# Second-expert phase: conditional ordering of the accumulating stores, per-row weight loads, and rescheduled table, first-weight and index work

A Trainium2 kernel in raw Bass, reviewed for correctness before it was run.

## The reference

~~~python
import numpy as np
import jax
import jax.numpy as jnp
def _softmax(x, axis=-1):
    return jax.nn.softmax(x, axis=axis)
def _gelu(x):
    return jax.nn.gelu(x, approximate=True)
def _silu(x):
    return jax.nn.silu(x)
def _sigmoid(x):
    return jax.nn.sigmoid(x)
def _layernorm(x, axis=-1, eps=1e-05):
    m = jnp.mean(x, axis=axis, keepdims=True)
    v = jnp.var(x, axis=axis, keepdims=True)
    return (x - m) / jnp.sqrt(v + eps)
def _scatter_add(tgt, idx, src, axis=0):
    return tgt.at[idx].add(src)
def _segment_sum(src, seg, n):
    return jax.ops.segment_sum(src, seg, n)
kernel_name = 'mk_xattn_ffn_d1_seqx_r4_61affb'
def setup_inputs(seed: int=0):
    np.random.seed(seed)
    _w = jnp.asarray
    def _rec_inputs():
        import jax
        import jax.numpy as jnp
        _rk = jax.random.key(seed)
        x = -0.000125 + 0.9999 * jax.random.normal(jax.random.fold_in(_rk, 1), (4, 512, 512), jnp.float32)
        _lenS = 512 - jax.random.randint(jax.random.fold_in(_rk, 7), (4,), 0, max(1, 512 // 4) + 1, jnp.int32)
        _lenS2 = 512 - jax.random.randint(jax.random.fold_in(_rk, 8), (4,), 0, max(1, 512 // 4) + 1, jnp.int32)
        itok_BxS_13_99985 = jax.random.randint(jax.random.fold_in(_rk, 11), (4, 512), 13, 99986, jnp.int32)
        _ctx_2048P = jax.random.normal(jax.random.fold_in(_rk, 12), (4, 16, 512), jnp.float32)
        _ctx_2048c = jax.random.dirichlet(jax.random.fold_in(_rk, 512), 0.3 * jnp.ones((16,), jnp.float32), (4, 512))
        _ctx_2048t = jnp.einsum('bsk,bkd->bsd', _ctx_2048c, _ctx_2048P)
        _ctx_2048t = _ctx_2048t * jax.lax.rsqrt(jnp.mean(jnp.square(_ctx_2048t)) + 1e-12) * 0.953939
        ctx_2048 = 6.82029e-06 + 0.0200006 * (_ctx_2048t + 0.3 * jax.random.normal(jax.random.fold_in(_rk, 612), (4, 512, 512), jnp.float32))
        return (x, itok_BxS_13_99985, ctx_2048)
    x, itok_BxS_13_99985, ctx_2048 = _rec_inputs()
    def _L0_xattn_setup():
        import jax, jax.numpy as jnp
        import numpy as np
        B, S, D = (4, 1024, 512)
        E = 4
        F = 2048 // E
        VOCAB = 25000
        key = jax.random.key(seed)
        k1, k2, k3, k4, k5 = jax.random.split(key, 5)
        hidden_states = jax.random.normal(k1, (B, S, D), dtype=jnp.float32)
        token_ids = jax.random.randint(k2, (B, S), 0, VOCAB, dtype=jnp.int64)
        Wg = jax.random.normal(k3, (E, F, D), dtype=jnp.float32) * 0.02
        Wu = jax.random.normal(k4, (E, F, D), dtype=jnp.float32) * 0.02
        Wd = jax.random.normal(k5, (E, D, F), dtype=jnp.float32) * 0.02
        return {'hidden_states': hidden_states, 'token_ids': token_ids, 'Wg': Wg, 'Wu': Wu, 'Wd': Wd}
    _L0_xattn_all = _L0_xattn_setup()
    _L0_xattn_in = {k: v for k, v in _L0_xattn_all.items() if k in ()}
    del _L0_xattn_all
    def _L0_ffn_setup():
        import jax, jax.numpy as jnp
        import numpy as np
        H = 512
        I = 256
        E = 32
        K = 4
        N_SHARED = 1
        EPS = 1e-06
        def _rmsnorm(x, w, eps=EPS):
            var = jnp.mean(jnp.square(x), axis=-1, keepdims=True)
            return x * jax.lax.rsqrt(var + eps) * w
        def _moe_core(x, gate_w, w13, w2):
            T = x.shape[0]
            N = T * K
            C = 2 * N // E
            logits = jnp.einsum('th,eh->te', x.astype(jnp.float32), gate_w.astype(jnp.float32))
            scores = jax.nn.softmax(logits, axis=-1)
            topk_w, topk_ids = jax.lax.top_k(scores, K)
            topk_w = topk_w / jnp.sum(topk_w, axis=-1, keepdims=True)
            flat_ids = topk_ids.reshape(-1)
            flat_w = topk_w.reshape(-1)
            order = jnp.argsort(flat_ids)
            sorted_eid = flat_ids[order]
            tok = order // K
            counts = jnp.zeros((E,), jnp.int32).at[flat_ids].add(1)
            starts = jnp.cumsum(counts) - counts
            pos = jnp.arange(N) - starts[sorted_eid]
            buf = jnp.zeros((E, C, x.shape[1]), x.dtype).at[sorted_eid, pos].set(x[tok], mode='drop')
            gu = jnp.einsum('ech,ehf->ecf', buf, w13)
            g, u = jnp.split(gu, 2, axis=-1)
            act = jax.nn.silu(g) * u
            eo = jnp.einsum('eci,eih->ech', act, w2)
            out_slots = eo[sorted_eid, pos]
            routed = jnp.zeros_like(x).at[tok].add(out_slots * flat_w[order][:, None])
            return routed
        key = jax.random.key(seed)
        ks = jax.random.split(key, 8)
        s = 1.0 / np.sqrt(H)
        si = 1.0 / np.sqrt(I)
        return {'hidden_states': jax.random.normal(ks[0], (1, 1024, H), jnp.float32), 'norm_w': jnp.ones((H,), jnp.float32), 'gate_w': jax.random.normal(ks[1], (E, H), jnp.float32) * s, 'w13': jax.random.normal(ks[2], (E, H, 2 * I), jnp.float32) * s, 'w2': jax.random.normal(ks[3], (E, I, H), jnp.float32) * si, 'shared_gate_w': jax.random.normal(ks[4], (H, I * N_SHARED), jnp.float32) * s, 'shared_up_w': jax.random.normal(ks[5], (H, I * N_SHARED), jnp.float32) * s, 'shared_down_w': jax.random.normal(ks[6], (I * N_SHARED, H), jnp.float32) * si}
    _L0_ffn_all = _L0_ffn_setup()
    _L0_ffn_in = {k: v for k, v in _L0_ffn_all.items() if k in ('norm_w', 'gate_w', 'w13', 'w2', 'shared_gate_w', 'shared_up_w', 'shared_down_w')}
    del _L0_ffn_all
    return {'x': x, 'itok_BxS_13_99985': itok_BxS_13_99985, 'ctx_2048': ctx_2048, 'L0_ffn_norm_w': _L0_ffn_in['norm_w'], 'L0_ffn_gate_w': _L0_ffn_in['gate_w'], 'L0_ffn_w13': _L0_ffn_in['w13'], 'L0_ffn_w2': _L0_ffn_in['w2'], 'L0_ffn_shared_gate_w': _L0_ffn_in['shared_gate_w'], 'L0_ffn_shared_up_w': _L0_ffn_in['shared_up_w'], 'L0_ffn_shared_down_w': _L0_ffn_in['shared_down_w']}
def reference(x, itok_BxS_13_99985, ctx_2048, L0_ffn_norm_w, L0_ffn_gate_w, L0_ffn_w13, L0_ffn_w2, L0_ffn_shared_gate_w, L0_ffn_shared_up_w, L0_ffn_shared_down_w):
    import jax
    import jax.numpy as jnp
    def _L0_xattn_ref(hidden_states, token_ids, Wg, Wu, Wd):
        import jax, jax.numpy as jnp
        import numpy as np
        B, S, D = (4, 1024, 512)
        E = 4
        F = 2048 // E
        VOCAB = 25000
        tokens_per_expert = VOCAB // E
        tid = jnp.clip(token_ids, 0, VOCAB - 1)
        expert_ids = jnp.minimum(tid // tokens_per_expert, E - 1)
        out = jnp.zeros_like(hidden_states)
        for e in range(E):
            g = jax.nn.silu(jnp.einsum('bsd,fd->bsf', hidden_states, Wg[e]))
            u = jnp.einsum('bsd,fd->bsf', hidden_states, Wu[e])
            y = jnp.einsum('bsf,df->bsd', g * u, Wd[e])
            out = jnp.where((expert_ids == e)[..., None], y, out)
        return out
    def _L0_ffn_ref(hidden_states, norm_w, gate_w, w13, w2, shared_gate_w, shared_up_w, shared_down_w):
        import jax, jax.numpy as jnp
        import numpy as np
        H = 512
        I = 256
        E = 32
        K = 4
        N_SHARED = 1
        EPS = 1e-06
        def _rmsnorm(x, w, eps=EPS):
            var = jnp.mean(jnp.square(x), axis=-1, keepdims=True)
            return x * jax.lax.rsqrt(var + eps) * w
        def _moe_core(x, gate_w, w13, w2):
            T = x.shape[0]
            N = T * K
            C = 2 * N // E
            logits = jnp.einsum('th,eh->te', x.astype(jnp.float32), gate_w.astype(jnp.float32))
            scores = jax.nn.softmax(logits, axis=-1)
            topk_w, topk_ids = jax.lax.top_k(scores, K)
            topk_w = topk_w / jnp.sum(topk_w, axis=-1, keepdims=True)
            flat_ids = topk_ids.reshape(-1)
            flat_w = topk_w.reshape(-1)
            order = jnp.argsort(flat_ids)
            sorted_eid = flat_ids[order]
            tok = order // K
            counts = jnp.zeros((E,), jnp.int32).at[flat_ids].add(1)
            starts = jnp.cumsum(counts) - counts
            pos = jnp.arange(N) - starts[sorted_eid]
            buf = jnp.zeros((E, C, x.shape[1]), x.dtype).at[sorted_eid, pos].set(x[tok], mode='drop')
            gu = jnp.einsum('ech,ehf->ecf', buf, w13)
            g, u = jnp.split(gu, 2, axis=-1)
            act = jax.nn.silu(g) * u
            eo = jnp.einsum('eci,eih->ech', act, w2)
            out_slots = eo[sorted_eid, pos]
            routed = jnp.zeros_like(x).at[tok].add(out_slots * flat_w[order][:, None])
            return routed
        B, S, Hd = hidden_states.shape
        residual = hidden_states
        h = _rmsnorm(hidden_states, norm_w)
        x = h.reshape(-1, Hd)
        routed = _moe_core(x, gate_w, w13, w2)
        shared = jax.nn.silu(x @ shared_gate_w) * (x @ shared_up_w) @ shared_down_w
        out = residual + (routed + shared).reshape(B, S, Hd)
        return out
    x = x + _L0_xattn_ref(_layernorm(x, axis=-1), itok_BxS_13_99985, ctx_2048, ctx_2048, ctx_2048)
    x = x + _L0_ffn_ref(_layernorm(x, axis=-1), L0_ffn_norm_w, L0_ffn_gate_w, L0_ffn_w13, L0_ffn_w2, L0_ffn_shared_gate_w, L0_ffn_shared_up_w, L0_ffn_shared_down_w)
    return x
_drawn_inputs = setup_inputs
def setup_inputs(seed=0):
    import zlib
    import numpy as np
    out = dict(_drawn_inputs(seed))
    spreads = {'L0_ffn_norm_w': (1.0, 0.2)}
    factors = {}
    for name, (base, spread) in spreads.items():
        noise = np.random.default_rng([zlib.crc32(name.encode()), seed]).standard_normal(out[name].shape)
        drawn = base * np.exp(spread * noise) if base else spread * noise
        out[name] = jnp.asarray(drawn.astype(out[name].dtype))
    for name, factor in factors.items():
        out[name] = (out[name] * factor).astype(out[name].dtype)
    return out
~~~

## The kernel before

This version passed the check below.

Parts that the change does not touch are left out, as marked.

~~~python
from contextlib import ExitStack
import concourse.bass as bass
from concourse import mybir
F32 = mybir.dt.float32
F32R = mybir.dt.float32r
BF16 = mybir.dt.bfloat16
I32 = mybir.dt.int32
U32 = mybir.dt.uint32
ALU = mybir.AluOpType
ACT = mybir.ActivationFunctionType
AX = mybir.AxisListType
P = 128
D = 512
C = D // P
TOKENS = 2048
G = TOKENS // P
E1 = 4
VOCAB = 25000
PER_EXPERT = VOCAB // E1
E2 = 32
K = 4
INNER = 256
CI = INNER // P
CAP = 2 * TOKENS * K // E2
MAX1 = 20
MAX2 = 96
MIN_PAIRS = 8
BACK1 = 7
RING = 4
SMALL = 2 * P
LARGE = 2 * P + P // 2
MIN_TURNS = E2 // 2
MAX_TURNS = E2
STEP_PAIRS1 = MAX1 // 2 + 1
PAD = P
LN_EPS = 1e-5
RMS_EPS = 1e-6
WHOLE = 1.5 * 2 ** 23
BELOW_HALF = 0.5 - 0.5 / P
W_SETS = 3
HL = C + CI
GROUPS = G // RING - 1
WARM = 24
TILES = ((0, 1), (2, 3, 4))
WIDTH = (SMALL, LARGE)
ROWS_OF = (P, P, P, P, P // 2)
BLOCK = (0, 0, 1, 1, 1)
# ... lines 48 to 121 left out
def expert_of(eng, table, b, turn):
    return eng.value_load(table[0:1, 0, bass.ds(turn + b * MAX_TURNS, 1)], min_val=0, max_val=E2 - 1)
def columns_of(eng, table, b, turn):
    v = eng.value_load(table[0:1, 1, bass.ds(turn + b * MAX_TURNS, 1)], min_val=0, max_val=P ** 3 - 1)
    return [v % P, (v // P) % P, v // (P * P)][0:len(TILES[b])]
# ... lines 127 to 142 left out
def semaphores(nc, stack, prefix, names):
    return {n: stack.enter_context(nc.semaphore(prefix + n)) for n in names}
# ... lines 145 to 151 left out
def build(nc, m):
    with ExitStack() as top:
        m.sb = lambda name, shape, dt, stack: stack.enter_context(nc.sbuf_tensor(name, shape, dt))
        tensors(nc, m, top)
        m.s = {n: top.enter_context(nc.semaphore(n)) for n in (
# ... lines 157 to 172 left out
def context(nc, m):
    with ExitStack() as st:
        def sb(name, shape, dt=F32):
            return m.sb(name, shape, dt, st)
        def ps(name, shape):
            return st.enter_context(nc.psum_tensor(name, shape, F32))
# ... lines 179 to 184 left out
        KEPT = 8
# ... lines 186 to 209 left out
        SHARED = 8
        STATIC = 12
# ... lines 212 to 221 left out
        M = sb("M1", [P, G, E1], BF16)
# ... lines 223 to 226 left out
        HOT = P + 2 * MAX1
# ... lines 228 to 236 left out
        def slot(t):
            return t.n if isinstance(t.n, int) and t.n < RING else t.par
        def last(t):
            return t.off >= -2
        def final(t):
# ... lines 242 to 247 left out
        def landed(eng, t):
            eng.wait_ge(gx[slot(t)], 16 if isinstance(t.n, int) and t.n < RING else 16 * t.half)
        def in_front(n):
            if not isinstance(n, int) or n > RING - 1:
# ... lines 252 to 256 left out
        def _(sp):
# ... lines 258 to 268 left out
            sp.wait_ge(m.s["consts"], 2)
            sp.dma_start(m.out[TOKENS:TOKENS + PAD, :], zeros).then_inc(m.s["zero_pad"], 16)
            sp.wait_ge(m.s["zero_pad"], 16)
            sp.wait_ge(m.s["early"], 1)
# ... lines 273 to 289 left out
        def _(pool):
# ... lines 291 to 307 left out
            nc.gpsimd.iota(m.pad_row[:], pattern=[[0, 1]], base=TOKENS + 1, channel_multiplier=1,
                           allow_small_or_imprecise_dtypes=True).then_inc(m.s["consts"], 1)
            nc.gpsimd.iota(m.part_id[:], pattern=[[0, 1]], base=0, channel_multiplier=1,
                           allow_small_or_imprecise_dtypes=True)
# ... lines 312 to 320 left out
            def pairs():
                pool.wait_ge(m.s["listed"], 2)
                return number_of_pairs(pool, m.tab1[0:1, 1, 0:1], MAX1)
            def emit(part, t):
                if part == "gather" and isinstance(t.n, int) and t.n < RING:
                    pool.wait_ge(m.s["listed"], 1)
                    for n in in_front(t.n):
                        pool.indirect_dma_start(xg[:, n], None, m.x, bass.IndirectOffsetOnAxis(ap=m.gather1[:, n:n + 1], axis=0)
                                                ).then_inc(gx[n], 16)
                elif part == "gather":
# ... lines 331 to 339 left out
                    m.carry(pool)
                    pool.indirect_dma_start(xg[:, t.par], None, m.x, bass.IndirectOffsetOnAxis(ap=rows, axis=0)).then_inc(gx[t.par], 16)
                elif part == "rstd1":
                    pool.wait_ge(s["mv1"], t.n + 1)
# ... lines 344 to 363 left out
                elif part == "scatter":
# ... lines 365 to 381 left out
                    pool.indirect_dma_start(m.hb_dram, bass.IndirectOffsetOnAxis(ap=sidx[:, room(t):room(t) + 1], axis=0),
                                            hb[:, room(t)].rearrange("p a n -> p (a n)"), None,
                                            bounds_check=TOKENS - 1, oob_is_err=False).then_inc(hbs[room(t)], 16)
            pipeline(pool, pairs, [("rstd1", 2), ("scatter", 9), ("rstd2", 7), ("gather", 0)], emit)
        @block.tensor
        def _(pe):
# ... lines 388 to 405 left out
            mm.then_inc(m.s["spread_row"], 1)
            pe.wait_ge(m.s["listed"], 2)
            pairs = number_of_pairs(pe, m.tab1[0:1, 1, 0:1], MAX1)
            expert = {}
# ... lines 410 to 444 left out
        def _(act):
# ... lines 446 to 455 left out
            high(3)
            act.wait_ge(m.s["listed"], 2)
            pairs = number_of_pairs(act, m.tab1[0:1, 1, 0:1], MAX1)
            def emit(part, t):
# ... lines 460 to 503 left out
        def _(dve):
# ... lines 505 to 535 left out
            ins = dve.scalar_tensor_tensor(out=sel[:, 2, :], in0=sel[:, 1, :], scalar=WHOLE, in1=sel[:, 0, :], op0=ALU.subtract, op1=ALU.subtract)
            def column(ap, n):
                return ap.rearrange("p (g o) -> p g o", o=1).to_broadcast([P, ap.shape[1], n])
            dve.tensor_tensor(hot[:, :, P + MAX1:], iota_tiles[:].rearrange("p (o n) -> p o n", o=1).to_broadcast([P, G, MAX1]),
                              column(sel[:, 1, :], MAX1), ALU.is_equal).then_inc(m.s["columns"], 1)
            k(ins)
            for i in range(G):
# ... lines 543 to 551 left out
            k(dve.tensor_tensor(tabf[:, 2, :], tabf[:, 1, :], ps_list[:, MAX1:], ALU.add))
            dve.tensor_scalar(m.gather1[:], tabf[:, 2, :], float(TOKENS - 1), None, ALU.min).then_inc(m.s["listed"], 1)
            dve.tensor_copy(m.scatter1[:], tabf[:, 2, :])
            k(dve.tensor_tensor(cmp[:], m.iota_row[0:1, 0:MAX1 + 1].rearrange("p (n o) -> p n o", o=1).to_broadcast([1, MAX1 + 1, E1]),
# ... lines 556 to 561 left out
            k(dve.tensor_copy(m.tab1[:, 1, 0:1], tbf[:, 1, 0:1]))
            dve.tensor_scalar(m.tab1[:, 1, 0:1], m.tab1[:, 1, 0:1], 1, None, ALU.logical_shift_right).then_inc(m.s["listed"], 1)
            dve.wait_ge(m.s["listed"], 2)
            pairs = number_of_pairs(dve, m.tab1[0:1, 1, 0:1], MAX1)
            def front_stats(n):
# ... lines 567 to 571 left out
            def emit(part, t):
# ... lines 573 to 615 left out
                elif part == "index":
                    if moving(t.n):
                        dve.wait_ge(gx[t.par], 16 * (t.half - 1))
                        m.carry(dve)
                        dve.tensor_copy(gidx[:, t.par:t.par + 1], m.gather1[:, bass.ds(t.n, 1)]).then_inc(s["gi"], 1)
                elif part == "rows":
                    emptied(dve, t)
                    m.carry(dve)
                    dve.tensor_copy(sidx[:, room(t):room(t) + 1], m.scatter1[:, bass.ds(t.n, 1)]).then_inc(s["si"], 1)
                elif part == "a":
                    dve.wait_ge(s["sil"], t.n + 1)
# ... lines 627 to 635 left out
                elif part == "x1":
# ... lines 637 to 650 left out
                    dve.scalar_tensor_tensor(out=rs2[:, t.par, 0:2], in0=slope[:], scalar=mv[:, 1, t.par, 1:2], in1=offset[:],
                                             op0=ALU.mult, op1=ALU.add).then_inc(s["var2"], 1)
                elif part == "hn" and final(t):
                    return
                elif part == "hn":
                    dve.wait_ge(s["x2"], t.n + 1)
                    if isinstance(t.n, int) and t.n == 0:
                        dve.wait_ge(m.s["norm_loaded"], 16)
                    emptied(dve, t)
# ... lines 660 to 663 left out
def hots_of(i):
    done = lambda n: min(G, (3 * n) // 2)
    return range(done(i - 2), done(i - 1)) if i >= 2 else range(0)
def shared_routing_and_experts(nc, m):
    with ExitStack() as st:
        def sb(name, shape, dt=F32):
            return m.sb(name, shape, dt, st)
        def ps(name, shape):
            return st.enter_context(nc.psum_tensor(name, shape, F32))
        s = semaphores(nc, st, "s_", (
            "base", "t1", "t1hi", "t1lo", "logits", "lrow", "back", "shifted", "exp", "top",
            "marked", "counted", "ranked", "g1", "sil", "a", "t2", "t2hi", "t2lo", "g2", "y", "sum0", "sum1", "sum2", "sum3", "sum4", "chain", "lent0", "lent1", "lent2", "lent3", "lent4", "lent5", "pchain",
            "tile_col", "tile_row", "hot", "table", "slots", "last_row", "selected", "hot_rows", "raw0_a", "raw0_b", "raw0_c", "raw1_a", "raw1_b", "raw1_c"))
        gx, raw, sums = [m.s[f"rows{i}"] for i in range(RING)], [{"rows_" + x: s[f"raw{i}_{x}"] for x in "abc"} for i in range(2)], [s[f"sum{i}"] for i in range(5)]
        LOAN = HL * D // (2 * C * P)
        PIECES = HL // 2
        TILED = 12
        TABLED = 9
        SPARE = 6
        EARLY = 5
        with ExitStack() as lent:
            spare_tiles = m.sb("spare_tiles", [P, SPARE, D], F32, lent)
        hot = sb("r_hot", [P, 2 * K, P + 3 * MAX2], F32R)
        both, xg = m.both, m.tokens
        lraw = both[0:E2, RING * D:RING * D + 4 * P].rearrange("p (b n) -> p b n", b=2)
        tmp = both[:, 0:2 * D].rearrange("p (k g e) -> p k g e", k=2, g=G)
        a = both[:, 4 * D:5 * D].rearrange("p (b n) -> p b n", b=2)
        softmax = sb("r_softmax", [P, 8 * E2])
        logits, prob = (softmax[:, i * 4 * E2:(i + 1) * 4 * E2].rearrange("p (a b e) -> p a b e", a=2, b=2) for i in range(2))
        xth = sb("s_xth", [P, G // 2 - LOAN, 2, C, P], F32R)
        xtl = sb("s_xtl", [P, G // 2 - LOAN, 2, C, P], F32R)
        ath = sb("s_ath", [P, 2, CI, P], F32R)
        atl = sb("s_atl", [P, 2, CI, P], F32R)
# ... lines 697 to 701 left out
        M = sb("r_m", [P, G, E2], BF16)
# ... lines 703 to 721 left out
        LATE = G - 2
# ... lines 723 to 741 left out
        ROWS = {"rows_a": slice(0, 2), "rows_b": slice(2, 4), "rows_c": slice(4, 6)}
# ... lines 743 to 756 left out
        def place(i):
            if 2 * RING <= i < 2 * RING + SPARE:
                return spare_tiles[:, i - 2 * RING], s[f"lent{i - 2 * RING}"], 16
            n = i if i < 2 * RING else i - SPARE
            return xg[:, n % RING], gx[n % RING], 16 * (n // RING + 1)
        def before(i):
            return i - RING if i < 2 * RING else i - RING - SPARE
        def halves(q):
            if q >= LOAN:
                return xth[:, q - LOAN], xtl[:, q - LOAN]
            part = slice(q * 2 * C * P, (q + 1) * 2 * C * P)
            return [w[:, W_SETS - 1].rearrange("p r n -> p (r n)")[:, part].rearrange("p (j c n) -> p j c n", j=2, c=C)
                    for w in (m.wh, m.wl)]
        def y_slot(i):
            return i % 2 if i < G - 3 else i - (G - 3) + 2
        def y_bank(i):
            return ps_rank if i == LATE else ps_y
        def y_turn(i):
            return i // 2 if i < G - 3 else 0
        def turned_hi(i):
            return halves(i // 2)[0][:, i % 2]
        def turned_lo(i):
            return halves(i // 2)[1][:, i % 2]
        def early(i):
            return {10: "rows_a", 11: "rows_b"}.get(i)
        def t1_bank(j, turn):
            return ps_table if j == 1 and isinstance(turn, int) and turn == 0 else e_t1[j]
        def part_of(j):
            return slice((j - TILES[BLOCK[j]][0]) * P, (j - TILES[BLOCK[j]][0]) * P + ROWS_OF[j])
        @block.sync
        def _(sp):
            pairs = number_of_pairs(sp, m.tab1[0:1, 1, 0:1], MAX1)
            for i in range(RING, G):
                if i % RING == 0 and i // RING < GROUPS:
                    m.stored(sp, i // RING)
                elif i % RING == 0:
                    for q in ("stored0", "stored1"):
                        sp.wait_ge(m.s[q], 16 * (pairs - 1))
                    for q in m.stored_last:
                        sp.wait_ge(q, 32)
                if i == 2 * RING:
                    sp.wait_ge(m.c["x1"], 2 * pairs)
                if not 2 * RING <= i < 2 * RING + SPARE:
                    sp.wait_ge(s["t1"], before(i) + 1)
                tile, landed, _ = place(i)
                sp.dma_start(tile, m.hb_dram[i * P:(i + 1) * P, 0:D]).then_inc(landed, 16)
            for i in range(RING):
                rows = slice(i * TOKENS // RING, (i + 1) * TOKENS // RING)
                sp.dma_start(m.out[rows, :], m.hb_dram[rows, D:2 * D]).then_inc(s["base"], 16)
            sp.wait_ge(e["counted"], 1)
            turns = number_of_turns(sp, m.tab2)
            def load(b, parts, turn):
                ex = bass.ds(expert_of(sp, m.tab2, b, turn), 1)
                for x in parts:
                    part = "rows_" + x
                    wait(sp, e_lo[b][part], turn)
                    sp.dma_start(m.raw[:, b, ROWS[part]], m.experts_w[ex].rearrange("o p r n -> p (o r) n")[:, ROWS[part]]).then_inc(raw[b][part], 16)
            load(0, "ab", 0)
            load(1, "ab", 0)
            load(0, "c", 0)
            load(1, "c", 0)
            load(0, "ab", 1)
            with sp.Fori(0, turns - 2) as turn:
                load(1, "ab", turn + 1)
                load(0, "c", turn + 1)
                load(0, "ab", turn + 2)
                load(1, "c", turn + 1)
            load(1, "ab", turns - 1)
            load(0, "c", turns - 1)
            load(1, "c", turns - 1)
            for b in range(2):
                for part in ROWS:
                    sp.wait_ge(raw[b][part], 16 * turns)
            m.carry(sp)
        @block.gpsimd
        def _(pool):
            k_ = Chain(pool, s["pchain"])
            for q in range(EARLY):
                rows = slice(2 * q, 2 * q + 2)
                pool.wait_ge(s["top"], q + 1)
                k_(nc.gpsimd.tensor_copy(eid[:, rows, :], idx8[:, rows, :]))
                k_(nc.gpsimd.tensor_tensor(oh[:, :, rows, :],
                                           m.iota_row[:, 0:E2].rearrange("p (k g e) -> p k g e", k=1, g=1).to_broadcast([P, K, 2, E2]),
                                           eid[:, rows, 0:K].rearrange("p g (k o) -> p k g o", o=1).to_broadcast([P, K, 2, E2]), ALU.subtract))
                k_(nc.gpsimd.tensor_scalar(oh[:, :, rows, :], oh[:, :, rows, :], 0.0, None, ALU.is_equal))
                k_(nc.gpsimd.tensor_tensor(two[:, :, rows, :], oh[:, 0:2, rows, :], oh[:, 2:4, rows, :], ALU.add))
                nc.gpsimd.tensor_tensor(M[:, rows, :], two[:, 0, rows, :], two[:, 1, rows, :], ALU.add).then_inc(s["marked"], 1)
            pool.wait_ge(s["base"], 16 * RING)
            def gather(j, turn):
                pool.wait_ge(e["gi"], 5 * turn + j + 1)
                wait(pool, e["t1"], 5 * (turn - 1) + j + 1)
                m.carry(pool)
                n = ROWS_OF[j]
                pool.indirect_dma_start(e_xg[j][0:n], None, hn_rows, bass.IndirectOffsetOnAxis(ap=gidx[0:n, j:j + 1], axis=0)).then_inc(e_gx[j], 16)
            def add(j, turn):
                pool.wait_ge(e["si"], 5 * turn + j + 1)
                pool.wait_ge(e["y"], 5 * turn + j + 1)
                if isinstance(turn, int) and j == 0:
                    for q in range(2, 5):
                        pool.wait_ge(sums[q], 16)
                for q in TILES[1 - BLOCK[j]]:
                    wait(pool, e_add[q], 16 * (turn + BLOCK[j]))
                m.carry(pool)
                n = ROWS_OF[j]
                pool.indirect_dma_start(m.out, bass.IndirectOffsetOnAxis(ap=sidx[0:n, j:j + 1], axis=0), e_y[j][0:n], None,
                                        compute_op=ALU.add).then_inc(e_add[j], 16)
            for i in range(G):
                if i == G - 4:
                    gather(0, 0)
                    gather(1, 0)
                if i == LATE:
                    for j in TILES[1]:
                        gather(j, 0)
                    for q in range(2):
                        pool.wait_ge(sums[q], 16 * ((G - 3 + 1 - q) // 2))
                for g in hots_of(i + 1):
                    pool.wait_ge(s["selected"], 1)
                    wait(pool, s["table"], (g - 1) * K)
                    for k in range(K):
                        row = nc.gpsimd.tensor_scalar(hot[:, g % 2 * K + k, 0:P], m.iota_row[:], sel[:, 2, g, k:k + 1], None, ALU.is_equal)
                    row.then_inc(s["hot_rows"], 1)
                pool.wait_ge(s["y"], i + 1)
                wait(pool, sums[y_slot(i)], 16 * y_turn(i))
                pool.dma_start(m.out[i * P:(i + 1) * P, :], y[y_slot(i)], accum_op=ALU.add).then_inc(sums[y_slot(i)], 16)
            turns = number_of_turns(pool, m.tab2)
            def step(turn, first=False, last=False):
                if not last:
                    gather(0, turn + 1)
                    gather(1, turn + 1)
                if not first:
                    for j in TILES[1]:
                        add(j, turn - 1)
                if not last:
                    for j in TILES[1]:
                        gather(j, turn + 1)
                for j in TILES[0]:
                    add(j, turn)
            step(0, first=True)
            with pool.Fori(1, turns - 1) as turn:
                step(turn)
            step(turns - 1, last=True)
            for j in TILES[1]:
                add(j, turns - 1)
            for q in e_add:
                pool.wait_ge(q, 16 * turns)
            m.carry(pool)
        @block.tensor
        def _(pe):
            def turn(dst, src, n):
                for c in range(n):
                    mm = pe.transpose(dst[:, c * P:(c + 1) * P], src[:, c * P:(c + 1) * P], m.ident[:])
                return mm
            def logits(q):
                pe.wait_ge(s["t1lo"], 2 * q + 2)
                wait(pe, s["lrow"], q - 1)
                hi, lo = halves(q)
                acc = ps_gu[q % 2][0:E2, 0:2 * P].rearrange("p (j n) -> p j n", j=2)
                for c in range(C):
# ... lines 915 to 971 left out
            def table(g):
                pe.wait_ge(s["hot_rows"], g + 1)
                for i in range(K):
                    pe.wait_ge(s["hot"], g * K + i + 1)
                    pe.matmul(ps_r, hot[:, g % 2 * K + i, 0:P], hot[:, g % 2 * K + i, P:], start=(g == 0 and i == 0),
                              stop=(g == G - 1 and i == K - 1)).then_inc(s["table"], 1)
            g1(0)
            g1(1)
# ... lines 980 to 989 left out
            for i in range(2, G + 2):
# ... lines 991 to 996 left out
                if i == TABLED:
                    pe.wait_ge(s["tile_col"], 1)
                    for r in range(4):
                        pe.matmul(ps_tab[:, r], cols[:, r:r + 1], m.ident[:, 0:2 * MAX_TURNS], start=True, stop=True)
                    pe.matmul(ps_over, over_col, m.ident[:, 0:MAX2], start=True, stop=True).then_inc(s["tile_row"], 1)
                if i == LATE:
                    pe.wait_ge(s["slots"], 1)
                    pe.matmul(ps_last, m.last_part[:], tabf[:, 1, :], start=True, stop=True).then_inc(s["last_row"], 1)
                if i == G + 1:
                    pe.wait_ge(e["listed"], 2)
                    for j in TILES[0]:
                        turned_rows(j, 0)
                g2(i - 2)
            turns = number_of_turns(pe, m.tab2)
            def gate_up(b, turn):
                k = 2 * turn + b
                first = isinstance(k, int) and k == 0
                pe.wait_ge(e_lo[b]["rows_b"], turn + 1)
                pe.wait_ge(e["t1lo"], 5 * turn + TILES[b][-1] + 1)
                for o in range(4):
                    if first:
                        pe.wait_ge(*((s["a"], G - 1), (s["a"], G), (e["listed"], 2), (s["y"], G))[o])
                    else:
                        pe.wait_ge(e["sil" if o < CI else "a"], 2 * (k - 1) + o % CI + 1)
                    f = slice(o * P, (o + 1) * P)
                    for c in range(C):
# ... lines 1023 to 1025 left out
            def down(j, turn):
                b = BLOCK[j]
                pe.wait_ge(e_lo[b]["rows_c"], turn + 1)
                pe.wait_ge(e["alo"], 2 * (2 * turn + b) + CI)
                wait(pe, e["y"], 5 * turn + (0, -1, 1, 2, 3)[j])
# ... lines 1031 to 1034 left out
                mm.then_inc(e["g2"], 1)
            def step(turn, first=False, last=False):
                gate_up(0, turn)
                turned_rows(2, turn)
                turned_rows(3, turn)
                if not first:
                    down(2, turn - 1)
                    down(3, turn - 1)
                turned_rows(4, turn)
                if not first:
                    down(4, turn - 1)
                if last:
                    down(0, turn)
                    down(1, turn)
                gate_up(1, turn)
                if not last:
                    turned_rows(0, turn + 1)
                    turned_rows(1, turn + 1)
                    down(0, turn)
                    down(1, turn)
            step(0, first=True)
            with pe.Fori(1, turns - 1) as turn:
                step(turn)
            step(turns - 1, last=True)
            for j in TILES[1]:
                down(j, turns - 1)
        @block.scalar
        def _(act):
            def weights(b, part, turn):
                act.wait_ge(raw[b][part], 16 * (turn + 1))
                if part == "rows_c":
                    wait(act, e["g2"], 5 * (turn - 1) + TILES[b][-1] + 1)
                else:
                    wait(act, e["gu"], 4 * (2 * (turn - 1) + b + 1))
                nc.scalar.activation(m.wh[:, b, ROWS[part]], m.raw[:, b, ROWS[part]], ACT.Copy).then_inc(e_hi[b][part], 1)
            def high_rows(j, turn):
                act.wait_ge(e["t1"], 5 * turn + j + 1)
                wait(act, e["gu"], 4 * (2 * (turn - 1) + BLOCK[j] + 1))
                n = ROWS_OF[j]
                nc.scalar.activation(e_xth[BLOCK[j]][:, :, part_of(j)], by(t1_bank(j, turn)[:, 0:C * n], C), ACT.Copy).then_inc(e["t1hi"], 1)
            for q in range(G // 2 + 3):
                if q < G // 2:
                    for i in (2 * q, 2 * q + 1):
                        act.wait_ge(s["t1"], i + 1)
                        nc.scalar.activation(turned_hi(i).rearrange("p c n -> p (c n)"), turned[i % RING][:], ACT.Copy).then_inc(s["t1hi"], 1)
# ... lines 1080 to 1088 left out
            for i in range(G + 2):
# ... lines 1090 to 1100 left out
                if i >= 2:
# ... lines 1102 to 1104 left out
                    if i - 2 == G - 1:
                        high_rows(0, 0)
                        high_rows(1, 0)
                        act.wait_ge(s["g2"], i - 1)
                        act.wait_ge(e["listed"], 2)
                    nc.scalar.activation(y[y_slot(i - 2)], y_bank(i - 2)[:], ACT.Copy).then_inc(s["y"], 1)
            turns = number_of_turns(act, m.tab2)
# ... lines 1112 to 1115 left out
            def high_a(b, i, turn):
                act.wait_ge(e["a"], 2 * (2 * turn + b) + i + 1)
                wait(act, e["g2"], 5 * (turn - 1) + TILES[b][-1] + 1)
                nc.scalar.activation(e_ath[b][:, i], e_a[b][:, i], ACT.Copy).then_inc(e["ahi"], 1)
            def scaled(j, column, turn):
                act.wait_ge(e["g2"], 5 * turn + j + 1)
                if isinstance(turn, int) and j in sum_of:
                    act.wait_ge(sums[sum_of[j]], 16)
                wait(act, e_add[j], 16 * turn)
                n = ROWS_OF[j]
                nc.scalar.activation(e_y[j][0:n], e_py[j][0:n], ACT.Copy, scale=m.weight2[0:n, bass.ds(column, 1)]).then_inc(e["y"], 1)
            def step(turn, first=False, last=False):
                weights(1, "rows_a", turn)
                silu(0, 0, turn)
# ... lines 1130 to 1171 left out
        def _(dve):
# ... lines 1173 to 1206 left out
            def t2lo(i):
                dve.wait_ge(s["t2hi"], i + 1)
                dve.tensor_tensor(atl[:, i % 2].rearrange("p c n -> p (c n)"), ps_t[i % 2][:, 0:INNER],
                                  ath[:, i % 2].rearrange("p c n -> p (c n)").bitcast(F32), ALU.subtract).then_inc(s["t2lo"], 1)
            def low_weights(b, part, turn):
                dve.wait_ge(e_hi[b][part], turn + 1)
                dve.tensor_tensor(m.wl[:, b, ROWS[part]], m.raw[:, b, ROWS[part]], m.wh[:, b, ROWS[part]].bitcast(F32),
                                  ALU.subtract).then_inc(e_lo[b][part], 1)
            def low_rows(j, turn):
                dve.wait_ge(e["t1hi"], 5 * turn + j + 1)
                n = ROWS_OF[j]
                dve.tensor_tensor(e_xtl[BLOCK[j]][:, :, part_of(j)], by(t1_bank(j, turn)[:, 0:C * n], C),
                                  e_xth[BLOCK[j]][:, :, part_of(j)].bitcast(F32), ALU.subtract).then_inc(e["t1lo"], 1)
            def gather_rows(b, turn, tiles=slice(0, 3)):
                columns = columns_of(dve, m.tab2, b, turn)
                for j, column in list(zip(TILES[b], columns))[tiles]:
                    wait(dve, e_gx[j], 16 * turn)
                    m.carry(dve)
                    dve.tensor_copy(gidx[:, j:j + 1], m.gather2[:, bass.ds(column, 1)]).then_inc(e["gi"], 1)
            def add_rows(b, turn):
                columns = columns_of(dve, m.tab2, b, turn)
                for j, column in zip(TILES[b], columns):
                    wait(dve, e_add[j], 16 * turn)
                    m.carry(dve)
                    dve.tensor_copy(sidx[:, j:j + 1], m.scatter2[:, bass.ds(column, 1)]).then_inc(e["si"], 1)
            def one_hot(g):
                base = g % 2 * K
# ... lines 1234 to 1289 left out
            for i in range(2, TILED + 1):
# ... lines 1291 to 1326 left out
                if i == 6:
# ... lines 1328 to 1340 left out
                    dve.tensor_scalar(over_col, m.ones[:], cols[:, 4:5], None, ALU.mult).then_inc(s["tile_col"], 1)
                if i == TABLED:
                    dve.wait_ge(s["tile_row"], 1)
                    k_(dve.tensor_copy(tabrow, ps_tab))
                    k_(dve.scalar_tensor_tensor(out=packed, in0=tabrow[:, 3], scalar=float(P), in1=tabrow[:, 2], op0=ALU.mult, op1=ALU.add))
                    k_(dve.scalar_tensor_tensor(out=packed, in0=packed, scalar=float(P), in1=tabrow[:, 1], op0=ALU.mult, op1=ALU.add))
                    dve.tensor_copy(m.tab2[:, 0, :], tabrow[:, 0])
                    dve.tensor_scalar(m.tab2[:, 2, 0:1], n_turns[0:1], float(-MIN_TURNS), None, ALU.add)
                    dve.tensor_scalar(m.tab2[:, 1, :], packed, float(MAX2 * (1 + P + P * P)), None, ALU.add).then_inc(e["counted"], 1)
                    dve.tensor_copy(over[:, 0, :], ps_over)
                    k_(dve.tensor_scalar(over[:, 1, :], ps_over, -1.0, 1.0, ALU.mult, ALU.add))
# ... lines 1352 to 1360 left out
            k_(dve.tensor_tensor(over[:, 3, :], over[:, 0, :], over[:, 3, :], ALU.mult))
            k_(dve.tensor_tensor(tabf[:, 2, :], over[:, 4, :], over[:, 3, :], ALU.add))
            dve.memset(m.gather2[:, MAX2:], 0)
            dve.memset(m.weight2[:, MAX2:], 0.0)
            dve.tensor_scalar(m.scatter2[:, MAX2:], m.pad_row[:].to_broadcast([P, P - MAX2]), -1.0, None, ALU.add)
            dve.tensor_scalar(m.gather2[:, 0:MAX2], tabf[:, 2, :], float(TOKENS - 1), 2.0, ALU.min, ALU.mult).then_inc(e["listed"], 1)
            dve.wait_ge(e["counted"], 1)
            dve.wait_ge(e["listed"], 1)
            gather_rows(0, 0)
            k_(dve.tensor_copy(tabf[:, 0, :], ps_r[:, MAX2:2 * MAX2]))
            dve.tensor_copy(m.scatter2[:, 0:MAX2], tabf[:, 1, :])
            dve.tensor_tensor(m.weight2[:, 0:MAX2], tabf[:, 0, :], ps_r[:, 2 * MAX2:], ALU.add).then_inc(e["listed"], 1)
            t2lo(TILED + 1)
            low_a(LATE)
            gather_rows(1, 0)
            t2lo(LATE)
            low_a(G - 1)
            t2lo(G - 1)
            low_rows(0, 0)
            low_rows(1, 0)
            turns = number_of_turns(dve, m.tab2)
            def gated(b, i, turn):
                dve.wait_ge(e["sil"], 2 * (2 * turn + b) + i + 1)
                dve.wait_ge(e["gu"], 4 * (2 * turn + b) + CI + i + 1)
                dve.tensor_tensor(e_a[b][:, i], e_a[b][:, i], e_gu[CI + i][:, 0:WIDTH[b]], ALU.mult).then_inc(e["a"], 1)
            def low_half(b, i, turn):
                dve.wait_ge(e["ahi"], 2 * (2 * turn + b) + i + 1)
                dve.tensor_tensor(e_atl[b][:, i], e_a[b][:, i], e_ath[b][:, i].bitcast(F32), ALU.subtract).then_inc(e["alo"], 1)
            def step(turn, first=False, last=False):
                if not last:
                    gather_rows(0, turn + 1)
                low_weights(1, "rows_a", turn)
                if not first:
                    add_rows(1, turn - 1)
                low_weights(1, "rows_b", turn)
                low_weights(0, "rows_c", turn)
                gated(0, 0, turn)
                low_half(0, 0, turn)
                gated(0, 1, turn)
                low_rows(2, turn)
                low_rows(3, turn)
                low_half(0, 1, turn)
                if last:
                    add_rows(0, turn)
                low_rows(4, turn)
                if not last:
                    gather_rows(1, turn + 1)
                    low_weights(0, "rows_a", turn + 1)
                    low_weights(0, "rows_b", turn + 1)
                    add_rows(0, turn)
                low_weights(1, "rows_c", turn)
                if last:
                    add_rows(1, turn)
                gated(1, 0, turn)
                low_half(1, 0, turn)
                gated(1, 1, turn)
                if not last:
                    low_rows(0, turn + 1)
                    low_rows(1, turn + 1)
                low_half(1, 1, turn)
            step(0, first=True)
            with dve.Fori(1, turns - 1) as turn:
                step(turn)
            step(turns - 1, last=True)
def kernel(x, itok_BxS_13_99985, ctx_2048, L0_ffn_norm_w, L0_ffn_gate_w, L0_ffn_w13, L0_ffn_w2,
           L0_ffn_shared_gate_w, L0_ffn_shared_up_w, L0_ffn_shared_down_w):
    import numpy as np
    import concourse.bacc as bacc
    from concourse.bass_utils import run_bass_kernel_spmd
    nc = bacc.Bacc("TRN2", target_bir_lowering=False, num_devices=1)
    arrays = {
        "x": x.reshape(TOKENS, D), "tid": itok_BxS_13_99985.reshape(G, P).T, "ctx_w": ctx_2048.transpose(0, 2, 1).reshape(E1, C, P, D).transpose(0, 2, 1, 3),
        "norm_w": L0_ffn_norm_w.reshape(1, D), "gate_w": L0_ffn_gate_w.T.reshape(C, P, E2).transpose(1, 0, 2), "experts_w": np.concatenate([L0_ffn_w13, L0_ffn_w2], 1).reshape(E2, HL, P, D).transpose(0, 2, 1, 3),
        "sg": L0_ffn_shared_gate_w, "su": L0_ffn_shared_up_w, "sd": L0_ffn_shared_down_w,
    }
    arrays = {"in_" + n: np.ascontiguousarray(a) for n, a in arrays.items()}
    given = {n: nc.dram_tensor(n, a.shape, mybir.dt.from_np(a.dtype), kind="ExternalInput").ap() for n, a in arrays.items()}
    m = Memory()
    m.cap = CAP
    m.x, m.tid, m.ctx_w, m.norm_w = given["in_x"], given["in_tid"], given["in_ctx_w"], given["in_norm_w"]
    m.gate_w, m.experts_w = given["in_gate_w"], given["in_experts_w"]
    m.sg, m.su, m.sd = given["in_sg"], given["in_su"], given["in_sd"]
    m.out = nc.dram_tensor("out", (TOKENS + PAD, D), F32, kind="ExternalOutput").ap()
    m.hb_dram = nc.dram_tensor("hb_dram", (TOKENS, 2 * D), F32, kind="Internal").ap()
    build(nc, m)
    result = run_bass_kernel_spmd(nc, [arrays], core_ids=[0])
    return result.results[0]["out"][:TOKENS].reshape(4, 512, D)
~~~

## The change

The change shortens the routed-expert loop. Each weight part arrives as two row-sized DMAs. The turn table is produced one iteration earlier, the first expert's weight split moves two iterations later, and index copies on the vector engine move behind weight and row work.
On the Pool queue, the first accumulating store of each block no longer always waits for the last store of the other block. It compares the largest token of its own tile with the smallest token of that other tile, and skips the full wait only if the two ranges cannot meet. The Pool loop is peeled so that this test starts at turn 2, once the token lists exist.

~~~diff
--- before.py
+++ after.py
@@ -677,9 +677,9 @@
         gx, raw, sums = [m.s[f"rows{i}"] for i in range(RING)], [{"rows_" + x: s[f"raw{i}_{x}"] for x in "abc"} for i in range(2)], [s[f"sum{i}"] for i in range(5)]
         LOAN = HL * D // (2 * C * P)
         PIECES = HL // 2
         TILED = 12
-        TABLED = 9
+        TABLED = 8
         SPARE = 6
         EARLY = 5
         with ExitStack() as lent:
             spare_tiles = m.sb("spare_tiles", [P, SPARE, D], F32, lent)
@@ -777,9 +777,9 @@
             return halves(i // 2)[0][:, i % 2]
         def turned_lo(i):
             return halves(i // 2)[1][:, i % 2]
         def early(i):
-            return {10: "rows_a", 11: "rows_b"}.get(i)
+            return {12: "rows_a", 13: "rows_b"}.get(i)
         def t1_bank(j, turn):
             return ps_table if j == 1 and isinstance(turn, int) and turn == 0 else e_t1[j]
         def part_of(j):
             return slice((j - TILES[BLOCK[j]][0]) * P, (j - TILES[BLOCK[j]][0]) * P + ROWS_OF[j])
@@ -809,9 +809,10 @@
                 ex = bass.ds(expert_of(sp, m.tab2, b, turn), 1)
                 for x in parts:
                     part = "rows_" + x
                     wait(sp, e_lo[b][part], turn)
-                    sp.dma_start(m.raw[:, b, ROWS[part]], m.experts_w[ex].rearrange("o p r n -> p (o r) n")[:, ROWS[part]]).then_inc(raw[b][part], 16)
+                    for r in range(ROWS[part].start, ROWS[part].stop):
+                        sp.dma_start(m.raw[:, b, r], m.experts_w[ex].rearrange("o p r n -> p (o r) n")[:, r]).then_inc(raw[b][part], 16)
             load(0, "ab", 0)
             load(1, "ab", 0)
             load(0, "c", 0)
             load(1, "c", 0)
@@ -825,9 +826,9 @@
             load(0, "c", turns - 1)
             load(1, "c", turns - 1)
             for b in range(2):
                 for part in ROWS:
-                    sp.wait_ge(raw[b][part], 16 * turns)
+                    sp.wait_ge(raw[b][part], 32 * turns)
             m.carry(sp)
         @block.gpsimd
         def _(pool):
             k_ = Chain(pool, s["pchain"])
@@ -847,16 +848,23 @@
                 wait(pool, e["t1"], 5 * (turn - 1) + j + 1)
                 m.carry(pool)
                 n = ROWS_OF[j]
                 pool.indirect_dma_start(e_xg[j][0:n], None, hn_rows, bass.IndirectOffsetOnAxis(ap=gidx[0:n, j:j + 1], axis=0)).then_inc(e_gx[j], 16)
-            def add(j, turn):
+            def token(part, column):
+                return pool.value_load(m.scatter2[part:part + 1, bass.ds(column, 1)], min_val=0, max_val=TOKENS + PAD - 1)
+            def meets(first, last):
+                return last >= first
+            def add(j, turn, unless=None):
                 pool.wait_ge(e["si"], 5 * turn + j + 1)
                 pool.wait_ge(e["y"], 5 * turn + j + 1)
-                if isinstance(turn, int) and j == 0:
+                if isinstance(turn, int) and turn == 0 and j == 0:
                     for q in range(2, 5):
                         pool.wait_ge(sums[q], 16)
                 for q in TILES[1 - BLOCK[j]]:
-                    wait(pool, e_add[q], 16 * (turn + BLOCK[j]))
+                    if unless and q == unless[0]:
+                        pool.wait_ge(e_add[q], 16 * (turn + BLOCK[j] - 1) + 16 * unless[1])
+                    else:
+                        wait(pool, e_add[q], 16 * (turn + BLOCK[j]))
                 m.carry(pool)
                 n = ROWS_OF[j]
                 pool.indirect_dma_start(m.out, bass.IndirectOffsetOnAxis(ap=sidx[0:n, j:j + 1], axis=0), e_y[j][0:n], None,
                                         compute_op=ALU.add).then_inc(e_add[j], 16)
@@ -878,26 +886,44 @@
                 pool.wait_ge(s["y"], i + 1)
                 wait(pool, sums[y_slot(i)], 16 * y_turn(i))
                 pool.dma_start(m.out[i * P:(i + 1) * P, :], y[y_slot(i)], accum_op=ALU.add).then_inc(sums[y_slot(i)], 16)
             turns = number_of_turns(pool, m.tab2)
-            def step(turn, first=False, last=False):
-                if not last:
-                    gather(0, turn + 1)
-                    gather(1, turn + 1)
-                if not first:
-                    for j in TILES[1]:
-                        add(j, turn - 1)
-                if not last:
-                    for j in TILES[1]:
-                        gather(j, turn + 1)
-                for j in TILES[0]:
-                    add(j, turn)
-            step(0, first=True)
-            with pool.Fori(1, turns - 1) as turn:
-                step(turn)
-            step(turns - 1, last=True)
+            def small_adds(turn):
+                small, large = columns_of(pool, m.tab2, 0, turn), columns_of(pool, m.tab2, 1, turn - 1)
+                add(0, turn, (4, meets(token(0, large[2]), token(P - 1, small[0]))))
+                add(1, turn)
+            def large_adds(turn):
+                small, large = columns_of(pool, m.tab2, 0, turn), columns_of(pool, m.tab2, 1, turn)
+                add(2, turn, (1, meets(token(0, small[1]), token(P - 1, large[0]))))
+                add(3, turn)
+                add(4, turn)
+            def gathers(b, turn):
+                for j in TILES[b]:
+                    gather(j, turn)
+            gathers(0, 1)
+            gathers(1, 1)
+            for j in TILES[0]:
+                add(j, 0)
+            gathers(0, 2)
             for j in TILES[1]:
-                add(j, turns - 1)
+                add(j, 0)
+            gathers(1, 2)
+            for j in TILES[0]:
+                add(j, 1)
+            gathers(0, 3)
+            for j in TILES[1]:
+                add(j, 1)
+            gathers(1, 3)
+            pool.wait_ge(e["listed"], 2)
+            small_adds(2)
+            with pool.Fori(3, turns - 1) as turn:
+                gathers(0, turn + 1)
+                large_adds(turn - 1)
+                gathers(1, turn + 1)
+                small_adds(turn)
+            large_adds(turns - 2)
+            small_adds(turns - 1)
+            large_adds(turns - 1)
             for q in e_add:
                 pool.wait_ge(q, 16 * turns)
             m.carry(pool)
         @block.tensor
@@ -1060,9 +1086,9 @@
                 down(j, turns - 1)
         @block.scalar
         def _(act):
             def weights(b, part, turn):
-                act.wait_ge(raw[b][part], 16 * (turn + 1))
+                act.wait_ge(raw[b][part], 32 * (turn + 1))
                 if part == "rows_c":
                     wait(act, e["g2"], 5 * (turn - 1) + TILES[b][-1] + 1)
                 else:
                     wait(act, e["gu"], 4 * (2 * (turn - 1) + b + 1))
@@ -1372,8 +1398,9 @@
             dve.tensor_tensor(m.weight2[:, 0:MAX2], tabf[:, 0, :], ps_r[:, 2 * MAX2:], ALU.add).then_inc(e["listed"], 1)
             t2lo(TILED + 1)
             low_a(LATE)
             gather_rows(1, 0)
+            low_weights(0, "rows_b", 0)
             t2lo(LATE)
             low_a(G - 1)
             t2lo(G - 1)
             low_rows(0, 0)
@@ -1389,36 +1416,34 @@
             def step(turn, first=False, last=False):
                 if not last:
                     gather_rows(0, turn + 1)
                 low_weights(1, "rows_a", turn)
+                low_weights(1, "rows_b", turn)
+                low_weights(0, "rows_c", turn)
                 if not first:
                     add_rows(1, turn - 1)
-                low_weights(1, "rows_b", turn)
-                low_weights(0, "rows_c", turn)
                 gated(0, 0, turn)
                 low_half(0, 0, turn)
                 gated(0, 1, turn)
                 low_rows(2, turn)
                 low_rows(3, turn)
                 low_half(0, 1, turn)
+                low_rows(4, turn)
                 if last:
                     add_rows(0, turn)
-                low_rows(4, turn)
                 if not last:
                     gather_rows(1, turn + 1)
                     low_weights(0, "rows_a", turn + 1)
                     low_weights(0, "rows_b", turn + 1)
-                    add_rows(0, turn)
                 low_weights(1, "rows_c", turn)
-                if last:
-                    add_rows(1, turn)
                 gated(1, 0, turn)
                 low_half(1, 0, turn)
                 gated(1, 1, turn)
                 if not last:
                     low_rows(0, turn + 1)
                     low_rows(1, turn + 1)
                 low_half(1, 1, turn)
+                add_rows(1 if last else 0, turn)
             step(0, first=True)
             with dve.Fori(1, turns - 1) as turn:
                 step(turn)
             step(turns - 1, last=True)
~~~

## The check

The check is the build for the chip, then a run in the instruction-level simulator with its race detector on. The run must end, and the outputs must be finite and agree with the reference within bounds. The ways it can end:

A. it passes
B. a data race: two accesses to the same memory (SBUF, PSUM or DRAM) that nothing orders, a PSUM bank conflict among them
C. a semaphore race: a wait that different increments can meet, or an increment or clear that is not ordered with a wait and can change what the wait sees
D. deadlock or hang: instructions wait on each other for ever, whether the build finds the cycle, the simulator stops, or the run times out
E. NaN or inf turns up in an output or on the way
F. wrong values: finite, but they differ from the reference by more than the check allows
G. a read of memory that was never written or still holds another tile's data, or an access out of bounds
H. the build refuses the kernel: no space, an operand or instruction that the hardware rules do not allow, or a check of the builder such as low-precision accumulation
I. the chip stops the program with an error

## The review, before the run

**Accumulating stores into `m.out`.** This is the riskiest part, since two read-modify-write DMAs on one row lose an addend.
- `add(0, turn)` still waits for `e_add[2]` and `e_add[3]` at `16 * turn`. Only tile 4 is relaxed, to `16 * (turn - 1) + 16 * cond`.
- `add(2, turn)` waits fully for tile 0 and relaxes tile 1 to `16 * turn + 16 * cond`.
- `add(1)`, `add(3)` and `add(4)` keep full waits.

Transitive ordering survives.
- `add(2, turn)` follows `add(1, turn)` on the Pool queue, which waited for tiles 2, 3 and 4 of turn-1.
- `add(0, turn)` follows `add(3, turn-1)`, which waited for tiles 0 and 1 of turn-1.
- The only unordered pairs left are (0, turn) with (4, turn-1), and (2, turn) with (1, turn). Those are exactly the pairs that `meets` tests.

**The range test.** It needs tokens ascending down a column; the rank-based list should give that, though its code is not shown.
- A partial tile has a pad row at partition 127. `TOKENS + 127 = 2175` is at least any first token, so it forces the wait.
- A full tile has no pad row, so it cannot meet the other tile's pads. An empty second tile starts at 2048, above any real token.
- `max_val=TOKENS + PAD - 1` is 2175, matching the pad rows and the size of `m.out`.

**Semaphore values of the relaxed wait.** With `cond` 0, the threshold was already reached. `scaled` waits for `e_add[j]` at `16 * turn` before refilling `e_y[j]`, and Pool waits for `y` before the next add. No later DMA's increments can stand in.

**Pool order.** Written out, the old sequence was g0(1) g1(1) small(0) g0(2) large(0) g1(2) small(1) and so on. The peeled version gives the same sequence. The loop `Fori(3, turns - 1)` gathers turns 4 to turns-1, adds large 2 to turns-3 and small 3 to turns-2, and the tail covers the rest. `MIN_TURNS` is 16, so the peel is legal. `turn == 0 and j == 0` keeps the `sums` wait where it was.

**Token reads.** `scatter2` is written before the second `listed` increment, and Pool waits `e["listed"], 2` before `small_adds(2)`. Columns lie in 0..127, inside `scatter2`.

**Split loads.** Two DMAs add 32 per turn to each `raw` semaphore. Both visible consumers changed, to `32 * (turn + 1)` and `32 * turns`. The next load waits for `e_lo`, which follows the activation's wait, so at most one pair is in flight per semaphore. SP's load order still matches the vector engine's order: 1ab, 0c, 0ab of the next turn, 1c.

**Vector reorder.** `si` still counts small(t), large(t), small(t+1). In the last step it is large(t-1), small(t), large(t). Delaying `add_rows(0, turn)` to the end of the step blocks only small(turn) on Pool. Everything the step needs before that point, such as g0(turn+1), sits earlier in the Pool queue. `scaled(0, turn)` needs only small(turn-1). No cycle found.

**First weights.** `early` now names 12 and 13. The vector loop ends at `TILED` = 12, so rows_a stays in it, assuming it calls `early(i)`. rows_b is the added `low_weights(0, "rows_b", 0)`. The scalar loop reaches 17, so it covers both. `gate_up(0, 0)` waits for rows_b, which comes after rows_a on the vector engine.

**Earlier table.** `tile_col` is produced at iteration 6; PE uses it at 8 and the vector engine waits at 8. The use and the wait are the old ones moved by one iteration. The bank of `ps_tab` is in omitted code, a small residual risk.

**Least trusted place:** `token` and `meets`. They use a register comparison as a 0/1 factor inside a wait value, and a register load from partition 127. Both depend on the builder accepting those forms and on `scatter2` being a 32-bit integer tensor. Its fellow index table `gather1` is used directly as DMA offsets, which suggests it is.

Chances: A 0.71, B 0.06, C 0.03, D 0.05, E 0.01, F 0.04, G 0.02, H 0.07, I 0.01.

Forecast: A

## The result

The version passed the check. It also gave the right result on a Trainium2 chip.

## Which parts matter

Each of these was run through the same check:

- the change without its part at lines 813 to 829 (from `sp.dma_start(m.raw[:, b, ROWS[part]], m.experts_w[ex].rearrange("o p r`) of the kernel before: deadlocked ("DeadlockException: Deadlock detected! / simulate(): machine quiescent with 40 timeline(s) still parked — deadlock: /   core 0 I-3722: parked on SemWait { wait: SyncWait { sync_type: semaphore, id: 189, ant_name: Some("s_y"), wait_mode: sem_ge_imm, wait_value: Some(11), wait_reg: None }, receive_overhead_ns: 8 }")
- the change without its part at lines 882 to 1064 (from `def step(turn, first=False, last=False):`) of the kernel before: failed with a semaphore race ("SemaphoreRace: Activation (I-5863) waits for semaphore $211 s_raw0_a >= 16, which can be met by SP (I-3293) (incremented it to 16) and also by SP (I-3298) (incremented it to 32): on hardware the wait may pass after either.")

## Why

**Weight loads.** Each of the parts `rows_a`, `rows_b` and `rows_c` spans two rows, so `for r in range(ROWS[part].start, ROWS[part].stop)` issues two DMAs that add 16 each. `act.wait_ge(raw[b][part], 32 * (turn + 1))` asks for the full sum. No third DMA can help reach it: the next load first executes `wait(sp, e_lo[b][part], turn)`, and that count follows the activation through `e_hi`.

Both left-out runs settle this coupling.

- **Old loads, new waits: deadlock.** On SP, `load(0, "ab", 0)` comes first and raises `s_raw0_a` to 16. Later in SP's code, `load(0, "ab", 1)` would raise it to 32, but it first waits for `e_lo[0]["rows_a"]` to reach 1. The vector engine's `low_weights` gives that count only after `e_hi`, which the scalar engine gives only after its own wait for 32. So scalar waits for SP's second load, SP for vector, and vector for scalar.
- The printed wait, `s_y` at 11, fits this. The eleventh `y` increment belongs to scalar trip i = 12, the trip that `early` now assigns to `rows_a`. Pool's `pool.wait_ge(s["y"], i + 1)` asks for 11 at i = 10. The message does not name the waiting engine.
- **New loads, old scalar wait: semaphore race.** "Activation (I-5863) waits for semaphore $211 s_raw0_a >= 16", which two SP increments can meet. This run also lacked the new Pool sequence, so it says nothing about that sequence on its own.

**Accumulating stores.** The Trainium skill's page "DMA: Bandwidth & Descriptors" says that nothing protects the bytes between an accumulate's read and its write. A dropped order can therefore lose an addend.

- `add(0, turn)` still waits for tiles 2 and 3 of turn-1. `add(1, turn)` waits for all three large tiles of turn-1.
- `add(2, turn)` still waits for tile 0 of the same turn. `add(3, turn)` and `add(4, turn)` wait for both small tiles.
- The freed pairs are (0, turn) with (4, turn-1), and (2, turn) with (1, turn). `meets(token(0, ...), token(P - 1, ...))` tests exactly these.
- A partly filled tile is expected to end in a pad row at 2048 + 127 = 2175, which forces the wait. This relies on tokens ascending within a column, which lines left out must give.
- When the test gives 0, the wait asks for a count that Pool has already seen. `add(1, turn - 1)` waited for tile 4 at 16 * (turn - 1). `add(3, turn - 1)` waited for tile 1 at 16 * turn.

Reading `token(0, small[0])` in place of `token(P - 1, small[0])` in the first test would compare the tile's smallest token instead of its largest and could free a real overlap (not run).

**Pool sequence.** The peeled code issues the same gathers and adds in the same order as the old `step`. `Fori(3, turns - 1)` covers gathers 4 to turns-1, large adds 2 to turns-3 and small adds 3 to turns-2. The tail adds large turns-2, small turns-1 and large turns-1. `MIN_TURNS` is 16, so the constant prefix always exists.

**Vector order.** `si` still counts small(t), then large(t). Outside the last step, moving `add_rows(0, turn)` to the end of the step holds back small(turn) and what stands behind it in Pool's queue. The gathers that the step needs stand earlier in Pool's queue.

**First weights.** With `rows_b` at trip 13 and the vector loop ending at `TILED` = 12, the added `low_weights(0, "rows_b", 0)` supplies the count that `gate_up(0, 0)` needs. Without it that wait would not be met (not run).

**Not settled.** No run isolates the range test, `TABLED = 8` or the vector reorder. How often the test gave 0 is not shown.

## On a chip

This version also gave the right result on a Trainium2 chip, but that says nothing of other inputs or timings. The freed stores depend on the token lists, and by the Trainium skill's page "DMA: Bandwidth & Descriptors" an overlapping accumulate can lose a write. That no such overlap arises for other inputs rests on the code's range test and on list-building lines that are left out.

## The review in hindsight

The forecast of A was right. The deciding step was the reduction to pairs: "The only unordered pairs left are (0, turn) with (4, turn-1), and (2, turn) with (1, turn)", followed by the match with what `meets` compares. The review also stated that the threshold for a 0 result had already been reached, so the relaxed wait could not hang or be met by a wrong increment.

The count "Two DMAs add 32 per turn to each `raw` semaphore" with "Both visible consumers changed" is the point that both left-out runs bear out. One of them deadlocked when the loads stayed single, and the other raced when the scalar wait stayed at 16. The remark that at most one pair is in flight per semaphore is what makes the sum a safe thing to wait for.

The reading of `early` was sound too. The printed wait on `s_y` at 11 fits a scalar engine stopped in trip 12.

The doubts it named concerned lines it could not see and forms such as a comparison inside a wait value. The pass shows that the builder accepts those forms. Two phrases were looser than the code. The pairs it lists are those between tiles of different blocks: adds of one block in the same turn do not wait for each other, before or after the change. And delaying `add_rows(0, turn)` blocks not only small(turn) but also what stands behind it in Pool's queue. Neither changes its conclusion.

## What to carry to other kernels

When one DMA is split into several on one semaphore, change the producer and every wait together. The runs above gave a deadlock when the scalar wait was raised but the loads were not split, and a semaphore race when the loads were split but the scalar wait was not raised. Check also that the next group cannot start before the DMAs that the wait counts have completed: the Trainium skill's page "DMA: Bandwidth & Descriptors" warns that increments of two DMAs in flight on one semaphore mix. When waits between accumulating stores are relaxed, list every pair that loses its order and show that each is disjoint or still waited for.
